# A change to a kernel

A Trainium2 kernel in raw Bass. Each change is traced through the code before it is run; then its result is given, and at the end why.

## The inputs

From the reference program:

~~~python
kernel_name = 'mk_vit_tower_cls_d1_tok_img768_r4_b27b77'
~~~

The reference program's inputs, by name, type and shape:

~~~text
x: float32 [64, 3, 224, 224]
cls_tok: float32 [1, 1, 192]
L0_tok_W_proj: float32 [192, 768]
L0_tok_b_proj: float32 [192]
L0_attn_wq: float32 [4, 192, 192]
L0_attn_wk: float32 [4, 192, 192]
L0_attn_wv: float32 [4, 192, 192]
L0_attn_wo: float32 [4, 192, 192]
L0_attn_w_gate: float32 [192, 768]
L0_attn_w_up: float32 [192, 768]
L0_ffn_gate_w: float32 [192, 4]
L0_ffn_gate_b: float32 [4]
L0_ffn_gate_center: float32 [4]
L0_ffn_w1: float32 [4, 192, 768]
L0_ffn_b1: float32 [4, 768]
L0_ffn_w2: float32 [4, 768, 192]
L0_ffn_b2: float32 [4, 192]
~~~

## The kernel

This version passes the check below. Parts that the changes do not touch are left out, as marked.

~~~python
from contextlib import ExitStack
import concourse.bass as bass
from concourse import mybir
F32 = mybir.dt.float32
F16 = mybir.dt.float16
ALU = mybir.AluOpType
ACT = mybir.ActivationFunctionType
AX_X = mybir.AxisListType.X
IMGS = 64
PAIR = 2
STEPS = IMGS // PAIR
TOK = 197
TP = PAIR * TOK
D = 192
KB = 96
DB = D // KB
PATCH = 768
PKT = PATCH // 128
E = 4
HD = 16
G = E * D // KB
HG = KB // HD
HU = HG // 2
HP = HG // 2
KS, QS = 3, 2
VW = 2 * HD + 1
WIN = 64
HID = 768
HM = HID // 128
ROWS = (128, TOK - 128)
QW = (0, 128)
KW0 = (0, TOK - 2 * 69)
KWN = (128, 138)
UNITS = G * 8
WSCALE = 256.0
INV = 1.0 / WSCALE
DVE_SHIFTS = (3,)
MASKED = 61440.0
MASK_ID = 16384.0
LN_EPS = 1e-5
def tile_of(tt):
    half, img = tt // 2, tt % 2
    return half, img, TOK * img + 128 * half, ROWS[half]
def unit_of(u):
    return u // 8, u // 4 % 2, u // 2 % 2, u % 2
def twos_of(g):
    return [(0, 3, 3 * (g // 3), g % 3)] if g < 6 else [(0, 2, 6, g - 6), (2, 1, g, 2)]
def vit_layer(nc, x_t, wp, tok_bias, wqkv, wo, wgu, gate_w, gate_bc, w1, b1, w2, b2, ident, mask_id,
              masks, out):
    with ExitStack() as ctx:
        def sb(name, shape, dt=F32):
            return ctx.enter_context(nc.sbuf_tensor(name, shape, dt))
        def sem(name):
            return ctx.enter_context(nc.semaphore(name))
# ... lines 55 to 65 left out
        ident_s = sb("ident_s", [128, 128])
        mask_id_s = sb("mask_id_s", [128, 128], F16)
        masks_s = sb("masks_s", [128, HU * sum(KWN)], F16)
        x_s = sb("x_s", [128, 2, PKT, TP], F16)
        h_next = sb("h_next", [128, 4, D])
        h = sb("h", [128, 4, D])
        z = sb("z", [128, 4, 256])
        zt1 = sb("zt1", [128, 3, TP], F16)
        zt2 = sb("zt2", [128, 3, TP], F16)
        stats = sb("stats", [128, 4, 6])
        mv = sb("mv", [128, 4, 2])
        veps = sb("veps", [128, 4])
        rstd = sb("rstd", [128, 4])
        power = sb("power", [128, 4])
        qt_f, kt_f = sb("qt_f", [128, 2 * G * TP], F16), sb("kt_f", [128, 2 * G * TP], F16)
        stacks_f = sb("stacks_f", [128, (KS * HG + QS * HP) * TP], F16)
        v_f = sb("v_f", [128, PAIR * 3 * E * 12 * VW], F16)
        qt = qt_f[0:KB].rearrange("p (g s t) -> p g s t", s=2, g=G)
        kt = kt_f[0:KB].rearrange("p (g s t) -> p g s t", s=2, g=G)
        ot = qt_f[:].rearrange("p (e c t) -> p e c t", e=E, c=4)
        kst = stacks_f[0:KB, 0:KS * HG * TP].rearrange("p (b h t) -> p b h t", b=KS, h=HG)
        qst = stacks_f[0:KB, KS * HG * TP:].rearrange("p (b h t) -> p b h t", b=QS, h=HP)
        v = v_f[:].rearrange("p (i n h c) -> p i n h c", i=PAIR, n=3, h=E * 12)
        XR, PR = 3, 4
        p_s = sb("p_s", [128, XR * HU * KWN[1]])
        sig = p_s[:, 0:4 * D].rearrange("p (t d) -> p t d", t=4)
        smin = sb("smin", [128, XR, HU])
        pt_f = sb("pt_f", [128, PR * 2 * HU * KWN[1]], F16)
        pt = pt_f[:].rearrange("p (r s n) -> p r s n", r=PR, s=2)
        gated = pt_f[:, 0:8 * D].bitcast(F32).rearrange("p (t d) -> p t d", t=4)
        o_raw = sb("o_raw", [128, 2, PAIR, HG, VW])
        o_rcp = sb("o_rcp", [128, 2, PAIR, HG, 1])
        o_e = sb("o_e", [128, 2, 4, 256])
        lg = sb("lg", [128, 4, E])
        top = sb("top", [128, 4, 1])
        onehot = sb("onehot", [128, 4, E])
        onehot_inv = sb("onehot_inv", [128, 4, E])
        oht = sb("oht", [E, TP], F16)
        GR = 3
        gel = sb("gel", [128, GR, TP])
        ht_f = sb("ht_f", [128, 2 * HM * TP], F16)
        ht = ht_f[:].rearrange("p (s m t) -> p s m t", s=2, m=HM)
        x_raw = ht_f[:].bitcast(F32).rearrange("p (k t) -> p k t", k=PKT)
        acc = sb("acc", [128, 4, D])
        bank = [ctx.enter_context(nc.psum_tensor(f"bank{n}", [128, 512], F32)) for n in range(8)]
# ... lines 111 to 116 left out
        merge_mm = sem("merge_mm")
        names = """patch_mm embedded z1_ready z2_ready z1t_mm z1t_hi z1t_lo z2t_mm z2t_hi z2t_lo var_ready rstd_ready
            proj_mm proj_hi proj_lo v_dup stacked0 stacked1 stacked2 scores_mm min_ready shifted p_ready pt_mm pt_hi pt_lo pv_mm
            o_copied o_summed o_rcp_ready o_twice o_ready ot_mm ot_hi ot_lo gu_mm sig_ready dve_own h_moved
            lg_mm onehot_ready oht_mm oht_ready b2_mm acc_ready hid_mm gel_ready ht_hi ht_lo ht_lo_dve ffn_mm
            x_hi x_lo""".split()
        S = {n: sem(n) for n in names}
# ... lines 124 to 126 left out
        stage_a = v_f[:].bitcast(F32)
        stage_b = stacks_f[:].bitcast(F32)
        merge_a = qt_f[0:KB].bitcast(F32)
        merge_b = kt_f[0:KB].bitcast(F32)
        wo_raw = merge_a[:, 0:DB * E * 256].rearrange("p (k e i) -> p k e i", k=DB, e=E)
        wgu_raw = merge_b[:, 0:G * 2 * D].rearrange("p (g n) -> p g n", g=G)
        def flat(t, part, rows):
            a = t[0:rows, part]
            n = len(a.shape)
            return a if n == 2 else a.rearrange({3: "p a b -> p (a b)", 4: "p a b c -> p (a b c)"}[n])
# ... lines 137 to 148 left out
        D_PASSES = ((0, 0, 0), (0, 0, 1), (1, 0, 0), (0, 1, 2), (1, 1, 2))
        def product(psum, passes):
            for n, (stat, mov) in enumerate(passes):
                mm = nc.tensor.matmul(psum, stat, mov, start=(n == 0), stop=(n == len(passes) - 1))
            return mm
        PATCH_BANK, PATCH_PARTS = 7, 3
        def patch_psum(tt):
            return bank[PATCH_BANK][0:tile_of(tt)[3], D * (tt % 2):D * (tt % 2) + D]
        def patch_part(pe, n):
            tt, part = divmod(n, PATCH_PARTS)
            _, _, c0, rows = tile_of(tt)
            if part == 0 and tt == 2:
                pe.wait_ge(S["embedded"], 1)
            passes = [(x_s[:, s, k, c0:c0 + rows], wp_s[:, m, k, :])
                      for k in range(PKT) for s, m in ((0, 0), (0, 1), (1, 0))]
            size = len(passes) // PATCH_PARTS
            for p in range(size * part, size * part + size):
                mm = nc.tensor.matmul(patch_psum(tt), *passes[p], start=(p == 0), stop=(p == len(passes) - 1))
            if part == PATCH_PARTS - 1:
                mm.then_inc(S["patch_mm"], 1)
        def turn(pe, z, ready, b0, done):
            for tt in range(4):
                _, _, c0, rows = tile_of(tt)
                if ready:
                    pe.wait_ge(S[ready], tt + 1)
                for blk in range(2):
                    mm = nc.tensor.transpose(bank[b0 + blk][:, c0:c0 + rows],
                                             z[0:rows, tt, 128 * blk:128 * blk + 128], ident_s[0:rows, 0:rows])
            mm.then_inc(S[done], 1)
        def high_of(act, b0, target, done, his):
            act.wait_ge(S[done], 1)
            for blk in range(2):
                nc.scalar.copy(target[:, 2 * blk, :], bank[b0 + blk][:, 0:TP]).then_inc(S[his], 1)
        def low_of(dve, b0, target, his, los):
            dve.wait_ge(S[his], 1)
            nc.vector.tensor_tensor(target[:, 1, :], bank[b0][:, 0:TP], target[:, 0, :],
                                    ALU.subtract).then_inc(S[los], 1)
            dve.wait_ge(S[his], 2)
            nc.vector.tensor_tensor(target[64:128, 2, :], bank[b0 + 1][64:128, 0:TP], target[64:128, 2, :],
                                    ALU.subtract).then_inc(S[los], 1)
        class Chain:
            def __init__(self, dve):
                self.dve, self.n = dve, 0
            def __call__(self, ins):
                self.n += 1
                ins.then_inc(S["dve_own"], 1)
                self.dve.wait_ge(S["dve_own"], self.n)
        def moments(chain, src, tt):
            half, img, _, rows = tile_of(tt)
            chain(nc.vector.bn_stats(stats[0:rows, tt, :], src[0:rows, tt, :]))
            chain(nc.vector.bn_aggr(mv[0:rows, tt, :], stats[0:rows, tt, :]))
            if img == 1:
                nc.vector.tensor_scalar(veps[0:rows, 2 * half:2 * half + 2], mv[0:rows, tt - 1:tt + 1, 1],
                                        LN_EPS, None, ALU.add).then_inc(S["var_ready"], 1)
        def inverse_std(pool, times):
            for half in range(2):
                t0, rows = 2 * half, ROWS[half]
                pool.wait_ge(S["var_ready"], 2 * times + half + 1)
                nc.gpsimd.tensor_tensor(rstd[0:rows, t0:t0 + 2], veps[0:rows, t0:t0 + 2],
                                        power[0:rows, t0:t0 + 2], ALU.pow).then_inc(S["rstd_ready"], 1)
        def normalise(dve, times, src, z, ready, tt):
            half, _, _, rows = tile_of(tt)
            dve.wait_ge(S["rstd_ready"], 2 * times + half + 1)
            for z0, z_n, s0 in ((0, D, 0), (D, 64, 128)):
                ins = nc.vector.tensor_scalar(z[0:rows, tt, z0:z0 + z_n], src[0:rows, tt, s0:s0 + z_n],
                                              mv[0:rows, tt, 0:1], rstd[0:rows, tt:tt + 1], ALU.subtract,
                                              ALU.mult)
            ins.then_inc(S[ready], 1)
        def add_token_bias(half):
            rows, t0 = ROWS[half], 2 * half
            return nc.vector.scalar_tensor_tensor(
                out=h_next[0:rows, t0:t0 + 2, :],
                in0=bank[PATCH_BANK][0:rows, 0:2 * D].rearrange("p (t d) -> p t d", t=2), scalar=INV,
                in1=tok_bias_s[0:rows, half:half + 1, :].broadcast_to([rows, 2, D]), op0=ALU.mult, op1=ALU.add)
        def logits():
            for tt in range(4):
                _, _, c0, rows = tile_of(tt)
                mm = product(bank[6][0:rows, E * tt:E * tt + E],
                             [(zt2[:, zi, c0:c0 + rows], gate_s[:, s, blk, :]) for s, blk, zi in D_PASSES])
            mm.then_inc(S["lg_mm"], 1)
# ... lines 229 to 255 left out
        def copy_onehot(dve):
            dve.wait_ge(S["oht_mm"], 1)
            nc.vector.tensor_copy(oht[:], bank[7][0:E, 0:TP]).then_inc(S["oht_ready"], 1)
        def bias2(pe):
            pe.wait_ge(S["oht_ready"], 1)
# ... lines 261 to 266 left out
        def add_bias2(dve):
            for half in range(2):
                rows, t0 = ROWS[half], 2 * half
                dve.wait_ge(S["b2_mm"], half + 1)
                nc.vector.tensor_tensor(acc[0:rows, t0:t0 + 2, :], h[0:rows, t0:t0 + 2, :],
                                        bank[6 + half][0:rows, 0:2 * D].rearrange("p (t d) -> p t d", t=2),
                                        ALU.add).then_inc(S["acc_ready"], 1)
        HID_BANK, OUT_BANK, EARLY = 6, 4, 2
        def hidden_mm(pe, a):
# ... lines 276 to 281 left out
        def expert_mm(pe, b):
            e, tt = b // 4, b % 4
            _, _, c0, rows = tile_of(tt)
            wait_low(pe, HM * e + HM - 1)
            wait_low(pe, HM * e + HM - 2)
            pe.wait_ge(S["acc_ready"], 2 + max(b - 1, 0))
            product(bank[OUT_BANK + b % 2][0:rows, 0:D], [(ht[:, s, m, c0:c0 + rows], w2_s[:, w, e, m, :])
                                                          for m in range(HM) for s, w in ((0, 0), (0, 1), (1, 0))]
                    ).then_inc(S["ffn_mm"], 1)
# ... lines 291 to 309 left out
        def hidden_high(eng, copy, a):
            e, m = divmod(a, HM)
            if m == 0 and e >= 1:
                eng.wait_ge(S["ffn_mm"], 4 * e)
            eng.wait_ge(S["gel_ready"], a + 1)
            copy(ht[:, 0, m, :], gel[:, a % GR, :]).then_inc(S["ht_hi"], 1)
        def experts_act(act):
            for a in range(HM * E):
                gelu(act, a)
                if a < HM:
                    hidden_high(act, nc.scalar.copy, a)
        def low_on_dve(a):
            return a >= HM and a % 2 == 1
        def wait_low(eng, a):
            done = S["ht_lo_dve" if low_on_dve(a) else "ht_lo"]
            eng.wait_ge(done, sum(low_on_dve(n) == low_on_dve(a) for n in range(a + 1)))
        def hidden_low(eng, tensor_tensor, a):
            eng.wait_ge(S["ht_hi"], a + 1)
            tensor_tensor(ht[:, 1, a % HM, :], gel[:, a % GR, :], ht[:, 0, a % HM, :], ALU.subtract
                          ).then_inc(S["ht_lo_dve" if low_on_dve(a) else "ht_lo"], 1)
        def experts_pool(pool, e):
            for a in range(HM * e, HM * e + HM):
                if not low_on_dve(a):
                    hidden_low(pool, nc.gpsimd.tensor_tensor, a)
# ... lines 334 to 341 left out
        def add_expert(dve, b):
            e, tt = b // 4, b % 4
            rows = tile_of(tt)[3]
            dve.wait_ge(S["ffn_mm"], b + 1)
            dve.wait_ge(S["acc_ready"], 2 + b)
            nc.vector.scalar_tensor_tensor(out=acc[0:rows, tt, :], in0=bank[OUT_BANK + b % 2][0:rows, 0:D],
                                           scalar=onehot_inv[0:rows, tt, e:e + 1], in1=acc[0:rows, tt, :],
                                           op0=ALU.mult, op1=ALU.add).then_inc(S["acc_ready"], 1)
        def store(sp, pair):
            for tt in range(4):
                half, img, _, rows = tile_of(tt)
                sp.wait_ge(S["acc_ready"], 2 + 4 * (E - 1) + tt + 1)
                sp.dma_start(out[pair, img, 128 * half:128 * half + rows, :],
                             acc[0:rows, tt, :]).then_inc(y_out, 16)
        with nc.Block() as block:
            @block.sync
            def _(sp):
                sp.dma_start(x_raw, x_t[0]).then_inc(x_in, 16)
                consts = [(ident_s, ident), (mask_id_s, mask_id), (masks_s, masks),
                          (tok_bias_s, tok_bias), (b1_s, b1)]
                sp.dma_start(gate_bc_s[:], gate_bc).then_inc(y_out, 16)
                sp.dma_start(wo_raw, wo).then_inc(const_in, 16)
                sp.dma_start(wgu_raw, wgu).then_inc(const_in, 16)
                for n, (stage, c0, cols, rows, src, _, _, free) in enumerate(splits):
                    if free:
                        sp.wait_ge(split_lo, free)
                    sp.dma_start(stage[0:rows, c0:c0 + cols], src).then_inc(stage_in, 16)
                    sp.wait_ge(stage_in, 16 * (n + 1))
                for dst, src in consts:
                    sp.dma_start(dst[:], src).then_inc(const_in, 16)
                sp.wait_ge(const_in, 16 * (2 + len(consts)))
            @block.scalar
            def _(act):
                for n, (stage, c0, cols, rows, _, target, scale, _) in enumerate(splits):
                    act.wait_ge(stage_in, 16 * (n + 1))
                    nc.scalar.activation(target(0), stage[0:rows, c0:c0 + cols], ACT.Copy,
                                         scale=scale).then_inc(split_hi, 1)
                for g in range(2 * E):
                    act.wait_ge(merge_mm, g + 1)
                    nc.scalar.activation(wgu_s[:, 0, g, :], bank[g][:, 0:2 * D], ACT.Copy,
                                         scale=WSCALE).then_inc(split_hi, 1)
                act.wait_ge(x_in, 16)
                nc.scalar.copy(x_s[:, 0], x_raw).then_inc(split_hi, 1)
            @block.vector
            def _(dve):
                for n, (stage, c0, cols, rows, _, target, scale, _) in enumerate(splits):
                    dve.wait_ge(split_hi, n + 1)
                    nc.vector.scalar_tensor_tensor(out=target(1), in0=stage[0:rows, c0:c0 + cols],
                                                   scalar=scale, in1=target(0), op0=ALU.mult,
                                                   op1=ALU.subtract).then_inc(split_lo, 1)
                for g in range(2 * E):
                    dve.wait_ge(split_hi, len(splits) + g + 1)
                    nc.vector.scalar_tensor_tensor(out=wgu_s[:, 1, g, :], in0=bank[g][:, 0:2 * D],
                                                   scalar=WSCALE, in1=wgu_s[:, 0, g, :], op0=ALU.mult,
                                                   op1=ALU.subtract).then_inc(split_lo, 1)
                dve.wait_ge(split_hi, len(splits) + 2 * E + 1)
                nc.vector.tensor_tensor(x_s[:, 1], x_raw, x_s[:, 0], ALU.subtract).then_inc(split_lo, 1)
                dve.wait_ge(split_lo, 4)
                nc.vector.memset(v[:, :, :, :, 2 * HD:VW], 1.0)
                nc.vector.memset(power[:], -0.5)
                for e in range(E):
                    nc.vector.memset(rank_s[:, e:e + 1], float(E - e))
            @block.tensor
            def _(pe):
                pe.wait_ge(const_in, 16 * 2)
                for g in range(2 * E):
                    e, i0 = g // 2, g % 2 * 128
                    for k in range(DB):
                        mm = nc.tensor.matmul(bank[g][:, 0:2 * D], wo_raw[:, k, e, i0:i0 + 128],
                                              wgu_raw[:, e * DB + k, :], start=(k == 0), stop=(k == DB - 1))
                    mm.then_inc(merge_mm, 1)
        with nc.Block() as block:
            @block.sync
            def _(sp):
                sp.dma_start(x_raw, x_t[1]).then_inc(x_in, 16)
            @block.tensor
            def _(pe):
                for n in range(4 * PATCH_PARTS):
                    patch_part(pe, n)
                turn(pe, z, "z1_ready", 4, "z1t_mm")
            @block.scalar
            def _(act):
                high_of(act, 4, zt1, "z1t_mm", "z1t_hi")
            @block.gpsimd
            def _(pool):
                inverse_std(pool, 0)
            @block.vector
            def _(dve):
                nc.vector.memset(kst, 0.0)
                chain = Chain(dve)
                for half in range(2):
                    dve.wait_ge(S["patch_mm"], 2 * half + 2)
                    add_token_bias(half).then_inc(S["embedded"], 1)
                    dve.wait_ge(S["embedded"], half + 1)
                    for img in range(PAIR):
                        moments(chain, h_next, 2 * half + img)
                for tt in range(4):
                    normalise(dve, 0, h_next, z, "z1_ready", tt)
                low_of(dve, 4, zt1, "z1t_hi", "z1t_lo")
                dve.wait_ge(S["z1t_mm"], 1)
                nc.vector.memset(z[:], 0.0)
                nc.vector.memset(h[:], 0.0)
# ... lines 444 to 448 left out
        def last_use(b):
            return max(n for n in range(len(proj)) if n % PB == b) + 1
        def proj_psum(n):
            kind, j = proj[n]
            if kind == "v":
                return bank[n % PB][0:ROWS[j // 4], 0:2 * D]
            return bank[n % PB][0:KB, 0:TP]
        def proj_target(n, part):
            kind, j = proj[n]
            if kind == "v":
                half, img, _, rows = tile_of(j // 2)
                return v[0:rows, img, 2 * half, 24 * (j % 2):24 * (j % 2) + 24, part * HD:part * HD + HD]
            return (kt if kind == "k" else qt)[:, j, part, :]
        def proj_src(n):
            p = proj_psum(n)
            return p.rearrange("p (h d) -> p h d", d=HD) if proj[n][0] == "v" else p
        def proj_scale(n):
            return -INV * HD ** -0.5 if proj[n][0] == "q" else INV
        def stacks_done(g):
            return sum(16 * 9 * len(twos_of(n)) for n in range(g % 3, g + 1, 3))
        def queries_left(e):
            return [g for g in range(2 * e + 2, G)
                    if any(j0 <= j < j0 + n for _, n, j0, _ in twos_of(g) for j in (2 * e, 2 * e + 1))]
        SR, TR = 3, 3
        T_BANK, O_BANK, OT_BANK = 3, 6, 7
        GU_BANKS = [u % SR for u in range(UNITS - SR, UNITS)] + [T_BANK]
        def o_bank(rows):
            return bank[O_BANK][0:rows, 0:PAIR * HG * VW].rearrange("p (i h c) -> p i h c", i=PAIR, h=HG)
        def p_slot(u):
            c0 = u % XR * HU * KWN[1]
            return p_s[0:ROWS[unit_of(u)[1]], c0:c0 + HU * KWN[unit_of(u)[1]]]
        def split_heads(ap):
            return ap.rearrange("p (h k) -> p h k", h=HU)
        def shift_on_dve(u):
            return u % 4 in DVE_SHIFTS
        LAG_T, LAG_PV = 2, 4
        LAG_OC, LAG_OR = 5, 6
        OT_STEP = 24
        OT_GAP = 2
        PATCH_STEP, PATCH_GAP = OT_STEP + OT_GAP + 1, 1
        PIPE = 16 * (E - 1) + OT_STEP + OT_GAP + 1
        def window_at(s, lag):
            u = s - lag
            return u // 4 if 0 <= u < UNITS and u % 4 == 3 else None
        def patch_at(s):
            n, half = s - PATCH_STEP, 2 * PATCH_PARTS
            if 0 <= n < half:
                return n
            return n - PATCH_GAP if half <= n - PATCH_GAP < 2 * half else None
        def turned_at(s):
            e, left = divmod(s - OT_STEP, 16)
            return (e, left // OT_GAP) if 0 <= e < E and left in (0, OT_GAP) else None
        with nc.Fori(0, STEPS) as i:
            with nc.Block(no_gpsimd_drain=True) as block:
                @block.sync
                def _(sp):
                    def stack(g):
                        sp.wait_ge(S["proj_lo"], len(proj) if g >= 3 else 2 * 3)
                        if g >= QS:
                            sp.wait_ge(S["scores_mm"], 8 * (g - QS + 1))
                        done = S[f"stacked{g % 3}"]
                        for two, n, j0, p in twos_of(g):
                            js = slice(j0, j0 + n)
                            for b in range(3):
                                q_part, k_part = ((0, 0), (0, 1), (1, 0))[b]
                                sp.dma_start(qst[32 * b:32 * b + 32, g % QS, two:two + n],
                                             qt[32 * p:32 * p + 32, js, q_part]).then_inc(done, 16)
                                for a in range(2):
                                    r0, k0, h0 = 32 * b + HD * a, 32 * p + HD * a, 2 * two + a
                                    sp.dma_start(kst[r0:r0 + HD, g % KS, h0:h0 + 2 * n - 1:2],
                                                 kt[k0:k0 + HD, js, k_part]).then_inc(done, 16)
                    stack(0)
                    for img in range(PAIR):
                        sp.wait_ge(S["proj_lo"], v_first + 2 * img + 2)
                        sp.dma_start(v[0:69, img, 1], v[KW0[1]:128, img, 0]).then_inc(S["v_dup"], 16)
                    for g in range(1, G):
                        stack(g)
                    sp.wait_ge(S["ffn_mm"], 4 * E)
                    sp.dma_start(x_raw, x_t[(i + 2) % STEPS]).then_inc(x_in, 16)
                    store(sp, (i + (STEPS - 1)) % STEPS)
                @block.tensor
                def _(pe):
                    turn(pe, z, None, 6, "z2t_mm")
                    for n, (kind, j) in enumerate(proj):
                        if n == AT_LOGITS:
# ... lines 534 to 541 left out
                        if kind == "v":
                            _, _, c0, rows = tile_of(j // 2)
                            w0 = 2 * D * (j % 2)
                            passes = [(zt1[:, zi, c0:c0 + rows], wqkv_s[:, s, 2, blk, w0:w0 + 2 * D])
                                      for s, blk, zi in D_PASSES]
                        else:
                            m = 0 if kind == "q" else 1
                            passes = [(wqkv_s[:, s, m, blk, KB * j:KB * j + KB], zt1[:, zi, :])
                                      for s, blk, zi in D_PASSES]
                        product(proj_psum(n), passes).then_inc(S["proj_mm"], 1)
                    def scores(u):
                        g, half, hh, img = unit_of(u)
                        q0, rows = TOK * img + QW[half], ROWS[half]
                        k0, kn = TOK * img + KW0[half], KWN[half]
                        if u % 8 == 0:
                            pe.wait_ge(S[f"stacked{g % 3}"], stacks_done(g))
                        if u >= SR:
                            pe.wait_ge(S["p_ready"], u - SR + 1)
                        else:
                            pe.wait_ge(S["proj_lo"], last_use(u))
                        ps = bank[u % SR][0:rows, 0:HU * kn]
                        m0 = half * HU * KWN[0]
                        nc.tensor.matmul(ps, mask_id_s[0:rows, 0:rows], masks_s[0:rows, m0:m0 + HU * kn],
                                         start=True, stop=False)
                        for two, j0, j1 in ((0, 0, 2), (1, 2, 3)) if hh == 0 else ((1, 0, 1), (2, 1, 3)):
                            h0 = HU * hh
                            mm = nc.tensor.matmul(ps[:, j0 * kn:j1 * kn], qst[:, g % QS, two, q0:q0 + rows],
                                                  kst[:, g % KS, h0 + j0:h0 + j1, k0:k0 + kn],
                                                  start=False, stop=(j1 == HU))
                        mm.then_inc(S["scores_mm"], 1)
                    def turn_p(u):
                        _, half, _, _ = unit_of(u)
                        rows, kn, nk = ROWS[half], KWN[half], (128, 69)[half]
                        pe.wait_ge(S["p_ready"], u + 1)
                        if u >= TR:
                            pe.wait_ge(S["pt_lo"], u - TR + 1)
                        else:
                            pe.wait_ge(S["proj_lo"], last_use(T_BANK + u))
                        for b in range(HU * kn // nk):
                            mm = nc.tensor.transpose(bank[T_BANK + u % TR][0:nk, b * nk:b * nk + rows],
                                                     p_slot(u)[:, b * nk:b * nk + nk],
                                                     ident_s[0:rows, 0:rows])
                        mm.then_inc(S["pt_mm"], 1)
                    def times_v(u):
                        g, half, hh, img = unit_of(u)
                        w = u // 4
                        rows, nk = ROWS[half], (128, 69)[half]
                        pe.wait_ge(S["pt_lo"], u + 1)
                        if u == 0:
                            pe.wait_ge(S["acc_ready"], 2)
                        if u == 4:
                            pe.wait_ge(S["v_dup"], 32)
                        if u % 4 == 0 and w >= 1:
                            pe.wait_ge(S["o_copied"], w)
                        for j in range(HU):
                            head = HG * g + HU * hh + j
                            passes = []
                            for b in range(1 + half):
                                c = ((1 + half) * j + b) * nk
                                passes += [(pt[0:nk, u % PR, s, c:c + rows], v[0:nk, img, half + b, head, :])
                                           for s in range(2)]
                            mm = product(o_bank(rows)[:, img, HU * hh + j, :], passes)
                        mm.then_inc(S["pv_mm"], 1)
                    def turn_o(e, blk):
                        pe.wait_ge(S["o_ready"], 4 * e + 4)
                        if 2 * e + blk > 0:
                            pe.wait_ge(S["ot_lo"], 2 * e + blk)
                        if e == 1:
                            pe.wait_ge(S["embedded"], 2)
                        for tt in range(4):
                            _, _, c0, rows = tile_of(tt)
                            mm = nc.tensor.transpose(bank[OT_BANK][:, c0:c0 + rows],
                                                     o_e[0:rows, e % 2, tt, 128 * blk:128 * blk + 128],
                                                     ident_s[0:rows, 0:rows])
                        mm.then_inc(S["ot_mm"], 1)
                    def gate_up(tt, experts):
                        _, _, c0, rows = tile_of(tt)
                        passes = [(ot[:, e, zi, c0:c0 + rows], wgu_s[:, s, 2 * e + blk, :])
                                  for e in range(E) for s, blk, zi in D_PASSES]
                        for n in range(len(D_PASSES) * experts[0], len(D_PASSES) * (experts[-1] + 1)):
                            mm = nc.tensor.matmul(bank[GU_BANKS[tt]][0:rows, 0:2 * D], *passes[n],
                                                  start=(n == 0), stop=(n == len(passes) - 1))
                        return mm
                    for s in range(PIPE):
                        if s < UNITS:
                            scores(s)
                        n = patch_at(s)
                        if n is not None:
                            if n == 0:
                                pe.wait_ge(S["x_lo"], 1)
                                pe.wait_ge(S["ot_lo"], 2)
                            patch_part(pe, n)
                        tt = s - UNITS
                        if 0 <= tt < 4:
                            if tt == 0:
                                pe.wait_ge(S["ot_lo"], 2 * (E - 1))
                            if tt < SR:
                                pe.wait_ge(S["p_ready"], UNITS - SR + tt + 1)
                            else:
                                pe.wait_ge(S["pt_lo"], UNITS)
                            gate_up(tt, range(0, E - 1))
                        if 0 <= s - LAG_T < UNITS:
                            turn_p(s - LAG_T)
                        if 0 <= s - LAG_PV < UNITS:
                            times_v(s - LAG_PV)
                        if turned_at(s):
                            turn_o(*turned_at(s))
                    turn(pe, z, "z1_ready", T_BANK + 1, "z1t_mm")
                    pe.wait_ge(S["ot_lo"], 2 * E)
                    for tt in range(4):
                        gate_up(tt, range(E - 1, E)).then_inc(S["gu_mm"], 1)
                    pe.wait_ge(S["z1t_lo"], 2)
                    experts_pe(pe)
                @block.scalar
                def _(act):
                    high_of(act, 6, zt2, "z2t_mm", "z2t_hi")
                    for n in range(len(proj)):
                        act.wait_ge(S["proj_mm"], n + 1)
                        nc.scalar.activation(proj_target(n, 0), proj_src(n), ACT.Copy,
                                             scale=proj_scale(n)).then_inc(S["proj_hi"], 1)
                        if n == PB:
                            act.wait_ge(x_in, 16 * i + 32)
                            nc.scalar.copy(x_s[:, 0], x_raw).then_inc(S["x_hi"], 1)
                    for s in range(PIPE):
                        w = window_at(s, LAG_OC)
                        if w is not None:
                            rows = ROWS[w % 2]
                            act.wait_ge(S["pv_mm"], 4 * w + 4)
                            if w >= 2:
                                act.wait_ge(S["o_ready"], w - 1)
                            nc.scalar.copy(o_raw[0:rows, w % 2], o_bank(rows)).then_inc(S["o_copied"], 1)
                        u = s - LAG_T
                        if 0 <= u < UNITS:
                            half = unit_of(u)[1]
                            nk, n = (128, 69)[half], HU * KWN[half]
                            act.wait_ge(S["pt_mm"], u + 1)
                            if u >= PR:
                                act.wait_ge(S["pv_mm"], u - PR + 1)
                            nc.scalar.copy(pt[0:nk, u % PR, 0, 0:n], bank[T_BANK + u % TR][0:nk, 0:n]
                                           ).then_inc(S["pt_hi"], 1)
                        if s < UNITS:
                            half = unit_of(s)[1]
                            rows, kn = ROWS[half], KWN[half]
                            if shift_on_dve(s):
                                act.wait_ge(S["shifted"], 1 + sum(shift_on_dve(j) for j in range(s)))
                                ins = nc.scalar.activation(p_slot(s), p_slot(s), ACT.Exp, scale=-1.0)
                            else:
                                act.wait_ge(S["min_ready"], s + 1)
                                if s >= XR:
                                    act.wait_ge(S["pt_mm"], s - XR + 1)
                                for j in range(HU):
                                    ins = nc.scalar.activation(
                                        p_slot(s)[:, j * kn:j * kn + kn], bank[s % SR][0:rows, j * kn:j * kn + kn],
                                        ACT.Exp, scale=-1.0, bias=smin[0:rows, s % XR, j:j + 1])
                            ins.then_inc(S["p_ready"], 1)
                        if turned_at(s):
                            e, blk = turned_at(s)
                            for g in queries_left(e):
                                act.wait_ge(S[f"stacked{g % 3}"], stacks_done(g))
                            act.wait_ge(S["ot_mm"], 2 * e + blk + 1)
                            nc.scalar.copy(ot[:, e, 2 * blk, :], bank[OT_BANK][:, 0:TP]
                                           ).then_inc(S["ot_hi"], 1)
                    high_of(act, T_BANK + 1, zt1, "z1t_mm", "z1t_hi")
                    for tt in range(4):
                        rows = tile_of(tt)[3]
                        act.wait_ge(S["gu_mm"], tt + 1)
                        nc.scalar.activation(sig[0:rows, tt, :], bank[GU_BANKS[tt]][0:rows, 0:D], ACT.Exp,
                                             scale=-INV).then_inc(S["sig_ready"], 1)
                    experts_act(act)
                @block.gpsimd
                def _(pool):
                    def divide(w):
                        half, g = w % 2, w // 2
                        e, gp, rows = g // 2, g % 2, ROWS[half]
                        o = o_e[0:rows, e % 2, 2 * half:2 * half + 2]
                        mine = o[:, :, KB * gp:KB * gp + KB].rearrange("p t (h d) -> p t h d", d=HD)
                        pool.wait_ge(S["o_copied"], w + 1)
                        if e >= 2 and gp == 0:
                            pool.wait_ge(S["ot_mm"], 2 * (e - 1))
                        nc.gpsimd.tensor_tensor(mine, o_raw[0:rows, w % 2, :, :, 0:HD],
                                                o_raw[0:rows, w % 2, :, :, HD:2 * HD],
                                                ALU.add).then_inc(S["o_summed"], 1)
                        pool.wait_ge(S["o_summed"], w + 1)
                        pool.wait_ge(S["o_rcp_ready"], w + 1)
                        rcp = o_rcp[0:rows, w % 2]
                        if gp == 1:
                            twice = o[:, :, D:256].rearrange("p t (h d) -> p t h d", d=HD)
                            nc.gpsimd.tensor_tensor(twice, mine[:, :, 2:HG], rcp[:, :, 2:HG].broadcast_to(
                                [rows, PAIR, HG - 2, HD]), ALU.mult).then_inc(S["o_twice"], 1)
                            pool.wait_ge(S["o_twice"], 2 * e + half + 1)
                        nc.gpsimd.tensor_tensor(mine, mine, rcp.broadcast_to([rows, PAIR, HG, HD]),
                                                ALU.mult).then_inc(S["o_ready"], 1)
                    pool.wait_ge(S["x_hi"], 1)
                    nc.gpsimd.tensor_tensor(x_s[:, 1], x_raw, x_s[:, 0], ALU.subtract).then_inc(S["x_lo"], 1)
                    pool.wait_ge(S["acc_ready"], 2)
                    nc.gpsimd.tensor_copy(h[:, 0:2], h_next[:, 0:2])
                    nc.gpsimd.tensor_copy(h[0:ROWS[1], 2:4], h_next[0:ROWS[1], 2:4]).then_inc(S["h_moved"], 1)
                    for w in range(2 * G - 2):
                        divide(w)
                    inverse_std(pool, 0)
                    divide(2 * G - 2)
                    divide(2 * G - 1)
                    experts_pool(pool, 0)
                    inverse_std(pool, 1)
                    for e in range(1, E):
                        experts_pool(pool, e)
                @block.vector
                def _(dve):
                    chain = Chain(dve)
                    low_of(dve, 6, zt2, "z2t_hi", "z2t_lo")
                    for n in range(len(proj)):
                        dve.wait_ge(S["proj_hi"], n + 1)
# ... lines 754 to 764 left out
                    for s in range(PIPE):
                        if s < UNITS:
                            half = unit_of(s)[1]
                            rows, kn = ROWS[half], KWN[half]
                            ps = split_heads(bank[s % SR][0:rows, 0:HU * kn])
                            least = smin[0:rows, s % XR, :]
                            dve.wait_ge(S["scores_mm"], s + 1)
                            nc.vector.tensor_reduce(least, ps, AX_X, ALU.min).then_inc(S["min_ready"], 1)
                            if shift_on_dve(s):
                                dve.wait_ge(S["min_ready"], s + 1)
                                if s >= XR:
                                    dve.wait_ge(S["pt_mm"], s - XR + 1)
                                nc.vector.tensor_tensor(split_heads(p_slot(s)), ps,
                                                        least.unsqueeze(2).broadcast_to([rows, HU, kn]),
                                                        ALU.subtract).then_inc(S["shifted"], 1)
                        u = s - LAG_T
                        if 0 <= u < UNITS:
                            half = unit_of(u)[1]
                            nk, n = (128, 69)[half], HU * KWN[half]
                            dve.wait_ge(S["pt_hi"], u + 1)
                            nc.vector.tensor_tensor(pt[0:nk, u % PR, 1, 0:n], bank[T_BANK + u % TR][0:nk, 0:n],
                                                    pt[0:nk, u % PR, 0, 0:n], ALU.subtract
                                                    ).then_inc(S["pt_lo"], 1)
                        w = window_at(s, LAG_OR)
                        if w is not None:
                            rows = ROWS[w % 2]
                            dve.wait_ge(S["o_copied"], w + 1)
                            if w >= 2:
                                dve.wait_ge(S["o_ready"], w - 1)
                            nc.vector.reciprocal(o_rcp[0:rows, w % 2], o_raw[0:rows, w % 2, :, :, 2 * HD:VW]
                                                 ).then_inc(S["o_rcp_ready"], 1)
                        n = patch_at(s - 1)
                        if n is not None and (n + 1) % (2 * PATCH_PARTS) == 0:
                            half = n // (2 * PATCH_PARTS)
                            if half == 0:
                                dve.wait_ge(S["h_moved"], 1)
                            dve.wait_ge(S["patch_mm"], 2 * half + 2)
                            add_token_bias(half).then_inc(S["embedded"], 1)
                        if s == UNITS:
                            dve.wait_ge(S["embedded"], 2)
                            for tt in range(4):
                                moments(chain, h_next, tt)
                        if s == UNITS + 2:
                            for tt in range(4):
                                normalise(dve, 0, h_next, z, "z1_ready", tt)
                        if turned_at(s):
                            e, blk = turned_at(s)
                            r0, third = ((0, 1), (64, 2))[blk]
                            dve.wait_ge(S["ot_hi"], 2 * e + blk + 1)
                            nc.vector.tensor_tensor(ot[r0:128, e, third, :], bank[OT_BANK][r0:128, 0:TP],
                                                    ot[r0:128, e, 2 * blk, :], ALU.subtract
                                                    ).then_inc(S["ot_lo"], 1)
                    low_of(dve, T_BANK + 1, zt1, "z1t_hi", "z1t_lo")
                    for tt in range(4):
                        rows = tile_of(tt)[3]
                        sg, gu, gu_psum = sig[0:rows, tt, :], gated[0:rows, tt, :], bank[GU_BANKS[tt]]
                        dve.wait_ge(S["sig_ready"], tt + 1)
                        chain(nc.vector.tensor_scalar(sg, sg, 1.0, None, ALU.add))
                        chain(nc.vector.reciprocal(sg, sg))
                        chain(nc.vector.scalar_tensor_tensor(out=gu, in0=gu_psum[0:rows, 0:D], scalar=INV,
                                                             in1=sg, op0=ALU.mult, op1=ALU.mult))
                        chain(nc.vector.scalar_tensor_tensor(out=gu, in0=gu_psum[0:rows, D:2 * D],
                                                             scalar=INV, in1=gu, op0=ALU.mult, op1=ALU.mult))
                        chain(nc.vector.tensor_tensor(h[0:rows, tt, :], h[0:rows, tt, :], gu, ALU.add))
                        moments(chain, h, tt)
# ... lines 830 to 835 left out
        with nc.Block() as block:
            @block.sync
            def _(sp):
                store(sp, STEPS - 1)
                sp.wait_ge(y_out, 64 * STEPS + 80)
            @block.tensor
            def _(pe):
                turn(pe, z, None, 6, "z2t_mm")
                pe.wait_ge(S["z2t_lo"], 2)
                logits()
                turn_onehot(pe)
                bias2(pe)
                pe.wait_ge(S["acc_ready"], 2)
                experts_pe(pe)
            @block.scalar
            def _(act):
                high_of(act, 6, zt2, "z2t_mm", "z2t_hi")
                experts_act(act)
            @block.gpsimd
            def _(pool):
                for e in range(E):
                    experts_pool(pool, e)
            @block.vector
            def _(dve):
                low_of(dve, 6, zt2, "z2t_hi", "z2t_lo")
                choose(dve, Chain(dve))
                copy_onehot(dve)
                dve.wait_ge(y_out, 64 * STEPS + 16)
                add_bias2(dve)
                for e in range(E):
                    experts_dve(dve, e)
def layouts(x, cls_tok, L0_tok_W_proj, L0_tok_b_proj, L0_attn_wq, L0_attn_wk, L0_attn_wv, L0_attn_wo,
# ... lines 868 to 871 left out
    def rows(a, kb):
        return a.reshape(-1, kb, *a.shape[1:]).swapaxes(0, 1)
    def packed(a):
        return np.stack([a[0:128], np.concatenate([a[128:D], a[128:D]])], 1)
# ... lines 876 to 883 left out
    gate_bc[:, 1] = L0_ffn_gate_center
    order = np.empty((G, HP), int)
    for g in range(G):
        for two, n, j0, row in twos_of(g):
            order[j0:j0 + n, row] = HP * g + two + np.arange(n)
    columns = (2 * HD * order.reshape(-1, 1) + np.arange(2 * HD)).reshape(-1)
    wq, wk, wv = (w.transpose(2, 0, 1).reshape(D, E * D) for w in (L0_attn_wq, L0_attn_wk, L0_attn_wv))
# ... lines 891 to 893 left out
    for half in range(2):
# ... lines 895 to 897 left out
        masks.append(np.tile(m, (1, HU)))
# ... lines 899 to 916 left out
def kernel(**inputs):
# ... lines 918 to 922 left out
    args = {n: nc.dram_tensor(f"{n}_dram", a.shape, mybir.dt.from_np(a.dtype), kind="ExternalInput").ap()
            for n, a in arrays.items()}
    out = nc.dram_tensor("out_dram", (STEPS, PAIR, TOK, D), F32, kind="ExternalOutput").ap()
# ... lines 926 to 929 left out
~~~

## The check

Each version is built for the chip and then run in the instruction-level simulator with its race detector on. The run must end, and the outputs must be finite and agree with the reference within bounds. A version can fail by a data race, a semaphore race, a deadlock, NaN or inf, wrong values, a read of memory that it has not written, or a refusal by the build. The simulator fills memory that was never written with NaN and refuses most reads of bytes that still belong to an earlier tile.

## Change 1, to the kernel above

~~~diff
--- before.py
+++ after.py
@@ -83,8 +83,8 @@
         qt = qt_f[0:KB].rearrange("p (g s t) -> p g s t", s=2, g=G)
         kt = kt_f[0:KB].rearrange("p (g s t) -> p g s t", s=2, g=G)
         ot = qt_f[:].rearrange("p (e c t) -> p e c t", e=E, c=4)
-        kst = stacks_f[0:KB, 0:KS * HG * TP].rearrange("p (b h t) -> p b h t", b=KS, h=HG)
-        qst = stacks_f[0:KB, KS * HG * TP:].rearrange("p (b h t) -> p b h t", b=QS, h=HP)
+        kst = stacks_f[:, 0:KS * HG * TP].rearrange("p (b h t) -> p b h t", b=KS, h=HG)
+        qst = stacks_f[:, KS * HG * TP:].rearrange("p (b h t) -> p b h t", b=QS, h=HP)
         v = v_f[:].rearrange("p (i n h c) -> p i n h c", i=PAIR, n=3, h=E * 12)
         XR, PR = 3, 4
         p_s = sb("p_s", [128, XR * HU * KWN[1]])
@@ -427,7 +427,7 @@
                 inverse_std(pool, 0)
             @block.vector
             def _(dve):
-                nc.vector.memset(kst, 0.0)
+                nc.vector.memset(stacks_f[:], 0.0)
                 chain = Chain(dve)
                 for half in range(2):
                     dve.wait_ge(S["patch_mm"], 2 * half + 2)
@@ -470,8 +470,8 @@
             return [g for g in range(2 * e + 2, G)
                     if any(j0 <= j < j0 + n for _, n, j0, _ in twos_of(g) for j in (2 * e, 2 * e + 1))]
         SR, TR = 3, 3
-        T_BANK, O_BANK, OT_BANK = 3, 6, 7
-        GU_BANKS = [u % SR for u in range(UNITS - SR, UNITS)] + [T_BANK]
+        T_BANK, O_BANK, OT_BANK = SR, SR + TR, 7
+        GU_BANKS = [u % SR for u in range(UNITS - SR, UNITS)] + [T_BANK] * (SR == 3)
         def o_bank(rows):
             return bank[O_BANK][0:rows, 0:PAIR * HG * VW].rearrange("p (i h c) -> p i h c", i=PAIR, h=HG)
         def p_slot(u):
@@ -481,12 +481,14 @@
             return ap.rearrange("p (h k) -> p h k", h=HU)
         def shift_on_dve(u):
             return u % 4 in DVE_SHIFTS
-        LAG_T, LAG_PV = 2, 4
-        LAG_OC, LAG_OR = 5, 6
-        OT_STEP = 24
-        OT_GAP = 2
-        PATCH_STEP, PATCH_GAP = OT_STEP + OT_GAP + 1, 1
-        PIPE = 16 * (E - 1) + OT_STEP + OT_GAP + 1
+        LAG_T, LAG_HI, LAG_LO, LAG_PV = 2, 3, 4, 5
+        LAG_OC, LAG_OR = 6, 7
+        OT_STEP, OT_GAP, OT_HI, OT_LO = 25, 3, 1, 2
+        PATCH_STEP, PATCH_GAP = OT_STEP + OT_GAP + OT_LO, 2
+        PATCH_LAG = 2
+        GU_STEPS = {64: 0, 66: 1, 69: 2, 70: 3}
+        LN_STEPS = (66, 68)
+        PIPE = 16 * (E - 1) + OT_STEP + OT_GAP + OT_LO + 1
         def window_at(s, lag):
             u = s - lag
             return u // 4 if 0 <= u < UNITS and u % 4 == 3 else None
@@ -561,7 +563,7 @@
                             pe.wait_ge(S["proj_lo"], last_use(u))
                         ps = bank[u % SR][0:rows, 0:HU * kn]
                         m0 = half * HU * KWN[0]
-                        nc.tensor.matmul(ps, mask_id_s[0:rows, 0:rows], masks_s[0:rows, m0:m0 + HU * kn],
+                        nc.tensor.matmul(ps, mask_id_s[:, 0:rows], masks_s[:, m0:m0 + HU * kn],
                                          start=True, stop=False)
                         for two, j0, j1 in ((0, 0, 2), (1, 2, 3)) if hh == 0 else ((1, 0, 1), (2, 1, 3)):
                             h0 = HU * hh
@@ -631,8 +633,14 @@
                                 pe.wait_ge(S["x_lo"], 1)
                                 pe.wait_ge(S["ot_lo"], 2)
                             patch_part(pe, n)
-                        tt = s - UNITS
-                        if 0 <= tt < 4:
+                        if 0 <= s - LAG_T < UNITS:
+                            turn_p(s - LAG_T)
+                        if 0 <= s - LAG_PV < UNITS:
+                            times_v(s - LAG_PV)
+                        if turned_at(s):
+                            turn_o(*turned_at(s))
+                        tt = GU_STEPS.get(s)
+                        if tt is not None:
                             if tt == 0:
                                 pe.wait_ge(S["ot_lo"], 2 * (E - 1))
                             if tt < SR:
@@ -640,13 +648,7 @@
                             else:
                                 pe.wait_ge(S["pt_lo"], UNITS)
                             gate_up(tt, range(0, E - 1))
-                        if 0 <= s - LAG_T < UNITS:
-                            turn_p(s - LAG_T)
-                        if 0 <= s - LAG_PV < UNITS:
-                            times_v(s - LAG_PV)
-                        if turned_at(s):
-                            turn_o(*turned_at(s))
-                    turn(pe, z, "z1_ready", T_BANK + 1, "z1t_mm")
+                    turn(pe, z, "z1_ready", OUT_BANK, "z1t_mm")
                     pe.wait_ge(S["ot_lo"], 2 * E)
                     for tt in range(4):
                         gate_up(tt, range(E - 1, E)).then_inc(S["gu_mm"], 1)
@@ -670,7 +672,7 @@
                             if w >= 2:
                                 act.wait_ge(S["o_ready"], w - 1)
                             nc.scalar.copy(o_raw[0:rows, w % 2], o_bank(rows)).then_inc(S["o_copied"], 1)
-                        u = s - LAG_T
+                        u = s - LAG_HI
                         if 0 <= u < UNITS:
                             half = unit_of(u)[1]
                             nk, n = (128, 69)[half], HU * KWN[half]
@@ -694,14 +696,14 @@
                                         p_slot(s)[:, j * kn:j * kn + kn], bank[s % SR][0:rows, j * kn:j * kn + kn],
                                         ACT.Exp, scale=-1.0, bias=smin[0:rows, s % XR, j:j + 1])
                             ins.then_inc(S["p_ready"], 1)
-                        if turned_at(s):
-                            e, blk = turned_at(s)
+                        if turned_at(s - OT_HI):
+                            e, blk = turned_at(s - OT_HI)
                             for g in queries_left(e):
                                 act.wait_ge(S[f"stacked{g % 3}"], stacks_done(g))
                             act.wait_ge(S["ot_mm"], 2 * e + blk + 1)
                             nc.scalar.copy(ot[:, e, 2 * blk, :], bank[OT_BANK][:, 0:TP]
                                            ).then_inc(S["ot_hi"], 1)
-                    high_of(act, T_BANK + 1, zt1, "z1t_mm", "z1t_hi")
+                    high_of(act, OUT_BANK, zt1, "z1t_mm", "z1t_hi")
                     for tt in range(4):
                         rows = tile_of(tt)[3]
                         act.wait_ge(S["gu_mm"], tt + 1)
@@ -777,7 +779,7 @@
                                 nc.vector.tensor_tensor(split_heads(p_slot(s)), ps,
                                                         least.unsqueeze(2).broadcast_to([rows, HU, kn]),
                                                         ALU.subtract).then_inc(S["shifted"], 1)
-                        u = s - LAG_T
+                        u = s - LAG_LO
                         if 0 <= u < UNITS:
                             half = unit_of(u)[1]
                             nk, n = (128, 69)[half], HU * KWN[half]
@@ -793,28 +795,28 @@
                                 dve.wait_ge(S["o_ready"], w - 1)
                             nc.vector.reciprocal(o_rcp[0:rows, w % 2], o_raw[0:rows, w % 2, :, :, 2 * HD:VW]
                                                  ).then_inc(S["o_rcp_ready"], 1)
-                        n = patch_at(s - 1)
+                        n = patch_at(s - PATCH_LAG)
                         if n is not None and (n + 1) % (2 * PATCH_PARTS) == 0:
                             half = n // (2 * PATCH_PARTS)
                             if half == 0:
                                 dve.wait_ge(S["h_moved"], 1)
                             dve.wait_ge(S["patch_mm"], 2 * half + 2)
                             add_token_bias(half).then_inc(S["embedded"], 1)
-                        if s == UNITS:
+                        if s == LN_STEPS[0]:
                             dve.wait_ge(S["embedded"], 2)
                             for tt in range(4):
                                 moments(chain, h_next, tt)
-                        if s == UNITS + 2:
+                        if s == LN_STEPS[1]:
                             for tt in range(4):
                                 normalise(dve, 0, h_next, z, "z1_ready", tt)
-                        if turned_at(s):
-                            e, blk = turned_at(s)
+                        if turned_at(s - OT_LO):
+                            e, blk = turned_at(s - OT_LO)
                             r0, third = ((0, 1), (64, 2))[blk]
                             dve.wait_ge(S["ot_hi"], 2 * e + blk + 1)
                             nc.vector.tensor_tensor(ot[r0:128, e, third, :], bank[OT_BANK][r0:128, 0:TP],
                                                     ot[r0:128, e, 2 * blk, :], ALU.subtract
                                                     ).then_inc(S["ot_lo"], 1)
-                    low_of(dve, T_BANK + 1, zt1, "z1t_hi", "z1t_lo")
+                    low_of(dve, OUT_BANK, zt1, "z1t_hi", "z1t_lo")
                     for tt in range(4):
                         rows = tile_of(tt)[3]
                         sg, gu, gu_psum = sig[0:rows, tt, :], gated[0:rows, tt, :], bank[GU_BANKS[tt]]
~~~

### Trace

1. Hunks in order.
- `kst` and `qst` become views over all 128 partitions of `stacks_f` (96 before).
- The memset before the loop covers `stacks_f[:]` instead of `kst`.
- `T_BANK, O_BANK, OT_BANK = SR, SR + TR, 7`; `GU_BANKS` gets a conditional tail.
- Lags: `LAG_HI`=3 and `LAG_LO`=4 are new, `LAG_PV` 4 to 5, `LAG_OC`/`LAG_OR` 6/7, `OT_STEP`=25, `OT_GAP`=3, `OT_HI`=1, `OT_LO`=2, `PATCH_STEP`, `PATCH_GAP`, `PATCH_LAG`, `GU_STEPS`, `LN_STEPS`, `PIPE`.
- The mask matmul takes 128 rows of `mask_id_s` and `masks_s`.
- Tensor queue: `gate_up` moves after `turn_p`, `times_v`, `turn_o`, and runs at `GU_STEPS`; the final `turn` names `OUT_BANK`.
- Scalar queue: the `pt_hi` copy runs at `LAG_HI`, the `ot_hi` copy one step after the turn.
- Vector queue: `pt_lo` at `LAG_LO`, token bias at `PATCH_LAG`, moments and normalise at 66 and 68, `ot_lo` two steps after the turn.

2. Widened operands. G = 4*192/96 = 8, HG = 6, HP = 3. `stacks_f` has (18+6)*394 = 9456 columns, and both views divide evenly. The stack DMAs write only rows 32*b..32*b+31 for b<3, rows 0..95. Who writes rows 96..127? `nc.vector.memset(stacks_f[:], 0.0)` does, in the second block, after `stage_b` has had its last use in the first block. Both matmul operands then have 128 partitions, and the extra rows contribute 0*0. Nothing in the printed loop rewrites those rows. Closed by that memset.

3. Mask matmul. `mask_id_s` is [128,128] and `masks_s` is [128, HU*sum(KWN)], and each is filled by a whole-tensor DMA. For half 1, stationary rows 69..127 in columns 0..68 should be off-diagonal zeros. The host code that fills them is left out, so the values are not settled here. Shapes agree and every byte is written.

4. Banks. SR=TR=3 gives T_BANK=3, O_BANK=6, and OUT_BANK=4 equals the old `T_BANK + 1`. UNITS=64, so `GU_BANKS` = [1, 2, 0, 3], as before. No bank moves.

5. Transpose chain of one unit u. PE transposes at step u+2, ACT copies high at u+3, DVE makes low at u+4, PE multiplies by v at u+5. Does the slot reuse turn into a cycle? `turn_p(u)` waits for `pt_lo` u-2, made by DVE for unit u-3 at step u+1, before u+2. The ACT copy waits for `pv_mm` u-3, made for unit u-4 at PE step u+1, before u+3. The low part waits for `pt_hi` u+1. No cycle here, and each read keeps its semaphore.

6. Output windows. w=0 has its last unit u=3: PE at step 8, ACT copy at 9, reciprocal at 10. `times_v(4)` at PE step 9 waits for `o_copied` 1. ACT step 9 makes that copy first, after `pv_mm` 4 from PE step 8. For e=0, w=3 ends at u=15: ACT at 21, DVE at 22, so `turn_o(0,0)` at 25 can get `o_ready` 4.

7. The turn schedule. `turned_at(s)` uses divmod(s-25,16) with left in (0,3): PE steps 25, 28, 41, 44, 57, 60, 73, 76. High parts come at 26, 29, 42, ..., 77 and low parts at 27, 30, 43, ..., 78. `PIPE` = 48+25+3+2+1 = 79, so step 78 is included.

8. The patch schedule. `PATCH_STEP` = 25+3+2 = 30, `PATCH_GAP` = 2, half = 6.
- Parts 0..5: s = 30..35.
- Second half: `n - PATCH_GAP` in 6..11 with n = s-30, so s = 38..43.
- Bias on DVE: `patch_at(s - 2)` is 5 at s=37 and 11 at s=45.
Part 0 at PE step 30 waits for `ot_lo` 2, which DVE makes in step 30. That step needs `scores_mm` 31, issued by `scores(30)` ahead of the patch wait, and `ot_hi` 2 from ACT step 29. This is satisfiable. Part 6 at step 38 waits for `embedded` 1, made on DVE at 37 after `patch_mm` 2 from part 5 at PE step 35. Also satisfiable.

9. Do the second half's parts collide with the turn at step 41? Both use bank 7: `PATCH_BANK` = 7 and `OT_BANK` = 7. In PE step 41 the queue holds `scores(41)`, `patch_part(pe, 9)`, `turn_p(39)`, `times_v(36)`, then `turn_o(1, 0)`, which contains
`if e == 1: pe.wait_ge(S["embedded"], 2)`.
The second `embedded` increment comes from `add_token_bias(1)` after `dve.wait_ge(S["patch_mm"], 2 * half + 2)`, that is `patch_mm` ≥ 4. The increments of `patch_mm` sit on parts 2, 5, 8 and 11. Part 8 ran at step 40, giving 3. The fourth belongs to part 11, at PE step 43, behind the wait on the same in-order stream. PE waits for DVE's bias, and the bias waits for PE's part 11.

10. Could an old value satisfy `embedded` ≥ 2? The second block also raises it to 2, and the clears are in lines not shown. The loop waits for static values from 1 up in every iteration (`proj_mm` n+1, `scores_mm` s+1, `patch_mm` 2 and 4), while only outside semaphores such as `x_in` use `16 * i + 32`. Static waits like these order anything only if the counts restart each iteration, so `embedded` starts at 0 and stands at 1 here.

11. Does the DVE reach step 45 on its own? No: at step 42 it waits for `scores_mm` 43, which PE issues only in step 42. So DVE stops at 42 as well. With the constants before the change the parts ended at step 39 and the turn came at 40, so the wait could be met. With the new ones the cycle does not depend on timing.

12. Remaining places. `GU_STEPS` 64, 66, 69, 70: the first needs `ot_lo` 6, made at DVE step 62, earlier. tt=3 needs `pt_lo` 64, made at DVE step 67, before 70. LN at 66 needs `embedded` 2, normalise at 68 follows it. None of this is reached.

13. Weighing. Nothing before PE step 41 shows an unordered access or unwritten bytes, and the new operand shapes are legal. The one certain fault is the circular wait: `turn_o(1, 0)` at 41 needs `embedded` 2, while part 11 is queued at 43. It occurs on every schedule. The forecast is a hang in the loop's first iteration, on the tensor queue.

Verdict before the run: it deadlocks (chance of passing: 3 in 100).

### Result

The version deadlocked.

~~~text
DeadlockException: Deadlock detected!
simulate(): machine quiescent with 34 timeline(s) still parked — deadlock:
  core 0 I-1597: parked on SemWait { wait: SyncWait { sync_type: semaphore, id: 108, ant_name: Some("embedded"), wait_mode: sem_ge_imm, wait_value: Some(2), wait_reg: None }, receive_overhead_ns: 29 }
  core 0 I-3136: parked on SemWait { wait: SyncWait { sync_type: semaphore, id: 127, ant_name: Some("min_ready"), wait_mode: sem_ge_imm, wait_value: Some(43), wait_reg: None }, receive_overhead_ns: 4 }
  core 0 I-3488: parked on SemWait { wait: SyncWait { sync_type: semaphore, id: 136, ant_name: Some("o_rcp_ready"), wait_mode: sem_ge_imm, wait_value: Some(9), wait_reg: None }, receive_overhead_ns: 35 }
~~~

## Trying a fix

Step 9 found this: the message's `embedded` wait for 2 is `turn_o(1, 0)` at step 41, ahead of part 11 at 43. `min_ready` 43 matches the vector queue stopped at step 42 (step 11). Two parts per token tile make the patch work end in time.

~~~diff
--- before.py
+++ after.py
@@ -152,5 +152,5 @@
                 mm = nc.tensor.matmul(psum, stat, mov, start=(n == 0), stop=(n == len(passes) - 1))
             return mm
-        PATCH_BANK, PATCH_PARTS = 7, 3
+        PATCH_BANK, PATCH_PARTS = 7, 2
         def patch_psum(tt):
             return bank[PATCH_BANK][0:tile_of(tt)[3], D * (tt % 2):D * (tt % 2) + D]
~~~

Parts now run at steps 30..33 and 36..39, nine of the 18 passes each. The biases fall at vector steps 35 and 41. Part 4 needs the first, and the turn at 41 needs the second, whose inputs `scores_mm` 42, `pt_hi` 38 and `patch_mm` 4 are all issued ahead of that turn. Accumulation order is unchanged. The remaining risk is a later fault that the hang hid, or a left-out use of `PATCH_PARTS`; neither looks likely. Chance of passing: 88 in 100.

The patched version passed the check.

The run confirms that the hang is gone and that the outputs agree in the simulator; the patched version was not run on a chip. The patch cures the fault: every retimed constant stays. It gives up the finer split, with nine patch matmuls per part instead of six.

## Why change 1 failed

The deciding rule is the code's wait order within one instruction stream: a wait cannot be met by work queued behind it. The Trainium skill's page on debugging hangs lists unsatisfiable semaphore waits as a cause, so a chip would hang too. Before the change, the second bias stood at vector step 40 and needed nothing that the tensor queue issues after the turn of that step.

The trace in hindsight. The forecast of a hang was right. Steps 8 and 9 decided it, and both hold. Step 10 rested on clears in left-out lines and inferred a restart from static waits; a stop on `embedded` 2 agrees with that. Step 3 left the mask rows to left-out host code; the patched version keeps the 128-row mask matmul, so its pass shows values within bounds for these inputs in the simulator. Step 12's later schedule, which the hang kept from being reached, ran unchanged in the patched version and passed.

To carry over. When step constants of a software pipeline are retimed, list the step of every producer part and of every wait, on each queue that the dependency passes through. A wait must not precede, on its own queue, an instruction whose result it needs, directly or through other queues.
